# A change to a kernel

A Trainium2 kernel in Tile. Each change is traced through the code before it is run; then its result is given, and at the end why.

## The inputs

From the reference program:

~~~python
kernel_name = 'mk_adj_resnorm_d2_adj_512_b29884'
def setup_inputs(seed: int = 0):
    np.random.seed(seed)
    _w = jnp.asarray
    def _rec_inputs():
        import jax
        import jax.numpy as jnp
        _gk = jax.random.key(seed)
        x = -0.0005207 + 1.001 * jax.random.normal(jax.random.fold_in(_gk, 1), (4096, 512), jnp.float32)
        _a = jax.random.bernoulli(jax.random.fold_in(_gk, 2), 0.0078125, (4096, 4096))
        _af = _a.astype(jnp.float32)
        adj = _af
        return x, adj
    x, adj = _rec_inputs()
    def _L0_gnn_setup():
        import jax, jax.numpy as jnp
        import numpy as np
        N = 4096
        IN = 512
        D = 128
        H = 4
        SLOPE = 0.2
        NEG = -1e+30
        key = jax.random.key(seed)
        ks = jax.random.split(key, 8)
        stdv = 1.0 / np.sqrt(H * D)
        inputs = jax.random.normal(ks[0], (N, IN), jnp.float32)
        adjacency = jax.random.randint(ks[1], (N, N), 0, 2).astype(jnp.float32)
        weight = jax.random.uniform(ks[2], (IN, H * D), jnp.float32, -stdv, stdv)
        weight_u = jax.random.uniform(ks[3], (H, D, 1), jnp.float32, -1.0, 1.0)
        weight_v = jax.random.uniform(ks[4], (H, D, 1), jnp.float32, -1.0, 1.0)
        bias = jax.random.uniform(ks[5], (1, H * D), jnp.float32, -stdv, stdv)
        proj_w = jax.random.normal(ks[6], (IN, H * D), jnp.float32) * 0.02
        proj_b = jnp.zeros((H * D,), jnp.float32)
        return {'inputs': inputs, 'adjacency': adjacency, 'weight': weight, 'weight_u': weight_u, 'weight_v': weight_v, 'bias': bias, 'proj_w': proj_w, 'proj_b': proj_b}
    _L0_gnn_all = _L0_gnn_setup()
    _L0_gnn_in = {k: v for k, v in _L0_gnn_all.items() if k in ('weight', 'weight_u', 'weight_v', 'bias', 'proj_w', 'proj_b', )}
    del _L0_gnn_all
    def _L1_gnn_setup():
        import jax, jax.numpy as jnp
        import numpy as np
        N = 4096
        INPUT_DIM = 512
        KEY_DIM = 64
        OUT_DIM = 512
        N_HEADS = 8
        IDENTITY_BIAS = 0.01
        MASK_VAL = 1e+16
        def _xavier(key, shape, gain=np.sqrt(2.0)):
            std = gain * np.sqrt(2.0 / (shape[-2] + shape[-1]))
            return jax.random.normal(key, shape, dtype=jnp.float32) * np.float32(std)
        key = jax.random.key(seed)
        kx, ka, kk, kq, kv, ko = jax.random.split(key, 6)
        node_matrix = jax.random.normal(kx, (N, INPUT_DIM), dtype=jnp.float32)
        adjacency_matrix = jax.random.bernoulli(ka, 0.01, (N, N)).astype(jnp.float32)
        Wks = _xavier(kk, (N_HEADS, INPUT_DIM, KEY_DIM))
        Wqs = _xavier(kq, (N_HEADS, INPUT_DIM, KEY_DIM))
        Wvs = _xavier(kv, (N_HEADS, INPUT_DIM, KEY_DIM))
        Wo = _xavier(ko, (N_HEADS, KEY_DIM, OUT_DIM))
        return {'node_matrix': node_matrix, 'adjacency_matrix': adjacency_matrix, 'Wks': Wks, 'Wqs': Wqs, 'Wvs': Wvs, 'Wo': Wo}
    _L1_gnn_all = _L1_gnn_setup()
    _L1_gnn_in = {k: v for k, v in _L1_gnn_all.items() if k in ('Wks', 'Wqs', 'Wvs', 'Wo', )}
    del _L1_gnn_all
    return {
        "x": x,
        "adj": adj,
        "L0_gnn_weight": _L0_gnn_in["weight"],
        "L0_gnn_weight_u": _L0_gnn_in["weight_u"],
        "L0_gnn_weight_v": _L0_gnn_in["weight_v"],
        "L0_gnn_bias": _L0_gnn_in["bias"],
        "L0_gnn_proj_w": _L0_gnn_in["proj_w"],
        "L0_gnn_proj_b": _L0_gnn_in["proj_b"],
        "L1_gnn_Wks": _L1_gnn_in["Wks"],
        "L1_gnn_Wqs": _L1_gnn_in["Wqs"],
        "L1_gnn_Wvs": _L1_gnn_in["Wvs"],
        "L1_gnn_Wo": _L1_gnn_in["Wo"],
    }
~~~

## The kernel

This version passes the check below. Parts that the changes do not touch are left out, as marked.

~~~python
from contextlib import ExitStack
import concourse.bass as bass
import concourse.tile as tile
from concourse import mybir
from concourse.masks import make_identity
from concourse._compat import with_exitstack
F32 = mybir.dt.float32
BF16 = mybir.dt.bfloat16
I32 = mybir.dt.int32
F8 = mybir.dt.float8e4
AF = mybir.ActivationFunctionType
ALU = mybir.AluOpType
AX = mybir.AxisListType
DRAM = bass.MemoryType.DRAM
PSUM = bass.MemoryType.PSUM
P = 128
# ... lines 17 to 29 left out
    def at(self, steps, fn):
        self.todo.append((self.n + steps, fn))
    def step(self):
        self.n += 1
        due = [fn for n, fn in self.todo if n <= self.n]
        self.todo = [(n, fn) for n, fn in self.todo if n > self.n]
        for fn in due:
            fn()
# ... lines 38 to 57 left out
):
    nc = tc.nc
    N, D = x.shape
    H0, D0, _ = weight_u.shape
    H1, _, KD = wks.shape
    NT = N // P
    NG = NT // 4
    KC = D // P
    PW = 1024
    NP = N // PW
    BT = PW // P
    LA = 6
    HP = P // KD
    const = ctx.enter_context(tc.tile_pool(name="gconst", bufs=1))
    small = ctx.enter_context(tc.tile_pool(name="gsmall", bufs=3))
    dram = ctx.enter_context(tc.tile_pool(name="gdram", bufs=1, space=DRAM))
    ident = const.tile([P, P], F32, name="ident")
# ... lines 75 to 77 left out
    base_d = [dram.tile([P, D], F32, name=f"base_d{i}") for i in range(NT)]
# ... lines 79 to 82 left out
    def on_all_partitions(src, n):
        return bass.AP(tensor=src.tensor, offset=src.offset, ap=[[0, P], [1, n]])
# ... lines 85 to 167 left out
    with tc.tile_pool(name="l0", bufs=1) as l0:
# ... lines 169 to 171 left out
        with tc.tile_pool(name="l0s", bufs=2) as sp, \
                tc.tile_pool(name="l0sp", bufs=2, space=PSUM) as ps:
            w_sb = sp.tile([P, KC, D], F32, name="w_sb", bufs=1)
            pw_sb = sp.tile([P, KC, D], F32, name="pw_sb", bufs=1)
            uv = sp.tile([P, 2, D], F32, name="uv", bufs=1)
            bb = sp.tile([P, 2, D], F32, name="bb", bufs=1)
            xs = {}
            def load_x(g):
                xs[g] = sp.tile([P, 4, D], F32, name="x_sb")
                nc.sync.dma_start(xs[g], rows(x, g))
# ... lines 182 to 189 left out
            for g in range(NG):
                if g + 1 < NG:
                    load_x(g + 1)
                xg = xs.pop(g)
                xT = sp.tile([P, KC, 4 * P], F32, name="xT")
                transpose_group(xT, xg, ps, "t_ps")
                f1 = sp.tile([P, 4, H0], F32, name="f1")
                for t in range(4):
                    i = 4 * g + t
                    s_ps = ps.tile([P, D], F32, name="s_ps")
# ... lines 200 to 202 left out
                    b_ps = ps.tile([P, D], F32, name="b_ps")
# ... lines 204 to 207 left out
                    for k, f in ((0, f1[:, t, :]), (1, f2[:, i, :])):
                        prod = sp.tile([P, H0, D0], F32, name="prod")
# ... lines 210 to 212 left out
                    base = sp.tile([P, D], F32, name="base")
# ... lines 214 to 223 left out
        with tc.tile_pool(name="l0w", bufs=2) as wp, \
                tc.tile_pool(name="l0r", bufs=LA + 2) as ring, \
                tc.tile_pool(name="l0p", bufs=1, space=PSUM) as ps:
# ... lines 227 to 231 left out
            def front0(i, h, c, z, m):
# ... lines 233 to 238 left out
                nc.scalar.activation(z, f1_b[:, h, c * PW:(c + 1) * PW], AF.Identity,
                                     bias=f2[:, i, h:h + 1], scale=1.0)
# ... lines 241 to 261 left out
    with tc.tile_pool(name="l1", bufs=1) as l1:
# ... lines 263 to 266 left out
        with tc.tile_pool(name="l1s", bufs=2) as sp, \
                tc.tile_pool(name="l1sp", bufs=2, space=PSUM) as ps:
# ... lines 269 to 281 left out
            for g in range(NG):
                if g + 1 < NG:
                    load_x1(g + 1)
                xT = sp.tile([P, KC, 4 * P], F32, name="x1T", bufs=1)
# ... lines 286 to 305 left out
        with tc.tile_pool(name="l1w", bufs=2) as wp, \
                tc.tile_pool(name="l1r", bufs=LA + 2) as ring, \
                tc.tile_pool(name="l1p", bufs=1, space=PSUM) as ps:
# ... lines 309 to 326 left out
            def front1(i, h, c, z, m):
# ... lines 328 to 337 left out
                s_ps = ps.tile([P, PW], F32, name="s_ps", bufs=2)
# ... lines 339 to 348 left out
            def finish1(i, o, nm, sums):
# ... lines 350 to 355 left out
                for c in range(KC):
                    nc.tensor.transpose(t_ps[:, c, :], flat[:, c * P:(c + 1) * P], ident)
                oT = wp.tile([P, KC, P], F32, name="oT", bufs=1)
# ... lines 359 to 363 left out
                y = x1t.pop(i)
# ... lines 365 to 367 left out
            attention(H1, KD, v, front1, finish1, ring, wp, ps,
                      lambda k: "vector" if k % 2 else "scalar")
@with_exitstack
def tile_gat_then_masked_attention(
# ... lines 372 to 375 left out
    weight: bass.AP,
    weight_u: bass.AP,
    weight_v: bass.AP,
    bias: bass.AP,
    proj_w: bass.AP,
    proj_b: bass.AP,
# ... lines 382 to 386 left out
):
    nc = tc.nc
    N, D = x.shape
    H0, D0, _ = weight_u.shape
    H1, _, KD = wks.shape
    NT = N // P
    G = 512
    NG = N // G
    GT = G // P
    KC = D // P
    HP = P // KD
    NP1 = H1 // HP
    CH = 8
    NCH = NT // CH
    W0 = D0 + 1
    W = 1024
    NW = N // W
    WT = W // P
    CJ = 4
    NCJ = NT // CJ
# ... lines 407 to 412 stand in the diff
    small = main.enter_context(tc.tile_pool(name="small", bufs=6))
    dram = main.enter_context(tc.tile_pool(name="dram", bufs=1, space=DRAM))
    ident = const.tile([P, P], F32, name="ident")
    make_identity(nc, ident)
    minus_half = const.tile([P, 1], F32, name="minus_half")
    nc.gpsimd.memset(minus_half, -0.5)
    ones = const.tile([P, KD], F32, name="ones")
# ... lines 420 to 426 stand in the diff
    adj_d = [[dram.tile([W, CJ * P], BF16, name=f"adj_d{w}_{c}") for c in range(NCJ)]
             for w in range(NW)]
    adjT_d = [[dram.tile([P, CJ, W], F8, name=f"adjT_d{w}_{c}") for c in range(NCJ)]
              for w in range(NW)]
    x1T_d = [dram.tile([P, KC, G], F32, name=f"x1T_d{g}") for g in range(NG)]
    k_d = [[dram.tile([P, 2, G], F32, name=f"k_d{m}_{c}") for c in range(NCH)]
           for m in range(NP1)]
    v_d = [[dram.tile([P, CH, P], F32, name=f"v_d{m}_{c}") for c in range(NCH)]
           for m in range(NP1)]
    q_d = [[dram.tile([P, G], F32, name=f"q_d{m}_{g}") for g in range(NG)]
           for m in range(NP1)]
    def on_all_partitions(src, n):
        return bass.AP(tensor=src.tensor, offset=src.offset, ap=[[0, P], [1, n]])
    def normal_factors(y):
# ... lines 441 to 445 left out
        nc.gpsimd.tensor_scalar(ve, mv[:, 1:2], EPS, None, op0=ALU.add)
        rs = small.tile([P, 1], F32, name="bn_rs")
        nc.gpsimd.tensor_tensor(rs, ve, minus_half, op=ALU.pow)
        nb = small.tile([P, 1], F32, name="bn_nb")
        nc.gpsimd.tensor_tensor(nb, mv[:, 0:1], rs, op=ALU.mult)
        nc.gpsimd.tensor_scalar(nb, nb, -1.0, None, op0=ALU.mult)
        return rs, nb
    def all_in_range():
# ... lines 454 to 458 left out
        nc.vector.tensor_reduce(ends[:, 0:1], total, AX.X, ALU.add)
        nc.vector.tensor_reduce(ends[:, 1:2], most, AX.X, ALU.add)
        for n, (value, limit, op) in enumerate((
# ... lines 462 to 468 left out
    def wait_by_tile(name, bufs, **kw):
        return tc.tile_pool(name=name, bufs=bufs, reuse_waits="tile", **kw)
    span = const.tile([P, NG, 4], F32, name="span")
    counted = const.tile([1, 1], I32, name="counted")
    right = main.enter_context(ExitStack())
    xp = right.enter_context(tc.tile_pool(name="xp", bufs=2, space=PSUM, side="right"))
    later = Later()
    order = (2, 3, 4, 5, 1, 6, 7)
    of_weights = {1: ((0, 0), (1, 1), ALU.add), 2: ((1, 0), (1, 1), ALU.add),
                  5: ((0, 0), (0, 1), ALU.add), 6: ((1, 0), (0, 0), ALU.subtract),
                  7: ((0, 1), (1, 1), ALU.subtract)}
    of_features = {1: ((0, 0), (1, 1), ALU.add), 3: ((0, 1), (1, 1), ALU.subtract),
                   4: ((1, 0), (0, 0), ALU.subtract), 6: ((0, 0), (0, 1), ALU.add),
                   7: ((1, 0), (1, 1), ALU.add)}
    plain_weights = {3: (0, 0), 4: (1, 1)}
    plain_features = {2: (0, 0), 5: (1, 1)}
    with tc.tile_pool(name="l0", bufs=NG) as l0, \
            tc.tile_pool(name="l0t", bufs=NCJ) as adjT_p, \
            tc.tile_pool(name="l0w", bufs=2) as wp, \
            tc.tile_pool(name="op", bufs=6, space=PSUM) as op:
        LA = 3
        fs, dj, sup, stage, adjT = {}, {}, {}, {}, {}
        fr_t, agg_t, az_t, o_t, p_t = {}, {}, {}, {}, {}
        pools = [(adjT_p, wp), None]
        passes = [(w, h) for w in range(NW) for h in range(H0)]
        steps = [(w, h, j) for w, h in passes for j in range(NT)]
        def narrow(w, c):
# ... lines 496 to 500 left out
            nc.gpsimd.dma_start(adj_d[w][c],
                                adj[w * W:(w + 1) * W, c * CJ * P:(c + 1) * CJ * P])
        def turn_in0(w, c):
            stage[w, c] = adjT_p.tile([P, CJ, W], BF16, name="stage", bufs=2)
            nc.sync.dma_start_transpose(stage[w, c], adj_d[w][c])
        def shrink(w, c, k):
            if k == 0:
                adjT[w, c] = pools[w % 2][0].tile([P, CJ, W], F8, name="adjT", bufs=NCJ)
            nc.scalar.activation(adjT[w, c][:, k, :], stage[w, c][:, k, :], AF.Copy,
# ... lines 510 to 512 left out
        def values(n, g):
            sup[n, g] = pools[n % 2][1].tile([P, GT, W0], F32, name="sup_t", bufs=NG)
            return sup[n, g]
        def load_fr(w, h):
            fr_t[w, h] = wp.tile([P, 2, W], F32, name="fr_t")
            src = fr_d[w]
            nc.sync.dma_start(
                fr_t[w, h],
                bass.AP(tensor=src.tensor, offset=src.offset + h * W,
                        ap=[[0, P], [H0 * W, 2], [1, W]]))
        def front(w, h, j):
            fr = fr_t[w, h]
            if j % 2 == 0:
                z = wp.tile([P, 2, W], F8, name="z")
                for k in range(2):
                    nc.scalar.activation(z[:, k, :], fr[:, 0, :], AF.Sign,
                                         bias=fs[j // GT][:, 0, (j + k) % GT, h:h + 1],
                                         saturate=False)
                az = wp.tile([P, 2, W], F8, name="az")
                nc.vector.tensor_tensor(
                    az.bitcast(I32), adjT[w, j // CJ][:, j % CJ:j % CJ + 2, :].bitcast(I32),
                    z.bitcast(I32), op=ALU.bitwise_and)
                az_t[w, h, j // 2] = az
            p = wp.tile([P, W], F32, name="p", bufs=LA + 1)
            nc.vector.scalar_tensor_tensor(p, fr[:, 1, :], dj[j // GT][:, j % GT, h:h + 1],
                                           az_t[w, h, j // 2][:, j % 2, :],
# ... lines 539 to 578 stand in the diff
                flat = fs[g].rearrange("p k t h -> p k (t h)")
                nc.vector.tensor_reduce(span[:, g, 0:2], flat, AX.X, ALU.max)
                nc.vector.tensor_reduce(span[:, g, 2:4], flat, AX.X, ALU.min)
                s0 = values(0, g)
                nc.gpsimd.tensor_copy(s0[:, :, D0], a[:, :, 0])
                nc.gpsimd.tensor_copy(s4[:, :, 1:, D0], a[:, :, 1:])
                for h in range(H0):
                    dst = s4[:, :, h, :] if h else s0
                    nc.gpsimd.tensor_tensor(dst[:, :, 0:D0], s4[:, :, h, 0:D0],
                                            a[:, :, h, None].to_broadcast([P, GT, D0]),
# ... lines 589 to 609 stand in the diff
                if c < NCJ - 1:
                    beside.setdefault(4 * c + 7, []).append(lambda c=c: turn_in0(0, c))
                if c < NCJ - 3:
                    for k in range(CJ):
                        beside.setdefault(4 * c + 12 + k // 2, []).append(
# ... lines 615 to 773 stand in the diff
            xTs[g] = pool.tile([P, KC, G], F32, name="xT1", bufs=2)
            nc.sync.dma_start(xTs[g], x1T_d[g])
        def block(w, m, c):
            return w.rearrange("p c h k -> p c (h k)")[:, 2 * c:2 * c + 2,
                                                       m * D // 2:(m + 1) * D // 2]
        with wait_by_tile("l0v", 2) as vp:
            pools[1] = vp, vp
            def beside_unit(w, h, j):
                n = w * H0 + h
                if n == 0:
                    for c, first in zip(range(NCJ - 3, NCJ), (LA, 3 * LA, 22)):
                        if first <= j < first + CJ:
                            shrink(0, c, j - first)
                    if j == LA + CJ:
                        turn_in0(0, NCJ - 1)
                if j == (2 * LA if n else 5 * LA) and n + 1 < len(passes):
                    w1, h1 = passes[n + 1]
                    load_fr(w1, h1)
# ... lines 792 to 797 stand in the diff
                        if u == 16 + (8 if w else 7) * c:
                            narrow(w + 1, c)
                        if u == first + step * c:
                            turn_in0(w + 1, c)
                        if u == min(first + 20 + step * c, H0 * NT - 1):
                            keep(w + 1, c)
                        if w == 0 and u == 98 + 3 * c:
                            keep(0, c)
                        for k in range(CJ):
                            if u == first + 14 + step * c + 4 * k // 3:
                                shrink(w + 1, c, k)
                elif u % 4 == 0 and NT <= u < NT + 4 * KC:
                    load_w(wk, wks, (u - NT) // 4)
                elif u == NT + 4 * KC + 16:
                    nc.vector.tensor_tensor(wk_low, block(wk, 1, 0), block(wk, 1, 1), op=ALU.add)
                elif h == H0 - 1 and j in (NT // 2, NT // 2 + CJ):
                    load_xT((j - NT // 2) // CJ)
            def finish(w, h, o):
                if h == 0:
                    agg_t[w] = turn_p.tile([P, WT, H0, D0], F32, name="agg", bufs=1)
                rinv = {}
                def invert(k):
                    width = min(BK, WT - k * BK)
                    den = small.tile([P, BK], F32, name="den")
                    nc.vector.tensor_scalar(den[:, 0:width], o[k][:, 0:width, D0], 1e-30, None,
# ... lines 823 to 825 left out
                def divide(t):
                    k, b = t // BK, t % BK
                    nc.scalar.activation(agg_t[w][:, t, h, :], o[k][:, b, 0:D0], AF.Copy,
                                         scale=rinv[k][:, b:b + 1])
                for k in range(len(o)):
                    later.at(2, lambda k=k: invert(k))
                for t in range(WT):
                    later.at(4 + t, lambda t=t: divide(t))
                    if h == H0 - 1:
                        later.at(5 + t, lambda t=t: add_base(w, t))
# ... lines 836 to 843 stand in the diff
                rs, nb = normal_factors(y)
                def normalise():
                    nc.scalar.activation(y, y, AF.Identity, bias=nb, scale=rs)
                    nc.sync.dma_start(x1_d[i], y)
                later.at(6, normalise)
                later.at(8 if w + 1 < NW else 11, lambda: turn(y, i))
            def turn(y, i):
                p = xp.tile([P, KC, P], F32, name="x_ps")
                for c in range(KC):
                    nc.tensor.transpose(p[:, c, :], y[:, c * P:(c + 1) * P], ident)
                later.at(2, lambda: turned(p, i))
            def turned(p, i):
                x1T = turn_p.tile([P, KC, P], F32, name="x1T", bufs=4)
                nc.scalar.activation(x1T, p, AF.Copy)
                nc.sync.dma_start(x1T_d[i // GT][:, :, i % GT * P:(i % GT + 1) * P], x1T)
            for n, (w, h, j) in enumerate(steps):
                if n + LA < len(steps):
                    beside_unit(*steps[n + LA])
                    front(*steps[n + LA])
                if j == 0:
                    o_t[w, h] = [op.tile([P, G], F32, name="o_ps")[:, 0:BK * W0].rearrange(
                        "p (b d) -> p b d", b=BK) for _ in range((WT + BK - 1) // BK)]
                o = o_t[w, h]
                p = p_t.pop((w, h, j))
                s = sup[w * H0 + h, j // GT][:, j % GT, :]
                for t in range(WT):
                    nc.tensor.matmul(o[t // BK][:, t % BK, :], p[:, t * P:(t + 1) * P], s,
                                     start=(j == 0 and t % BK == 0), stop=(j == NT - 1),
                                     skip_group_check=True)
                if j == NT - 1:
                    finish(w, h, o_t.pop((w, h)))
                later.step()
            for _ in range(2 + WT):
                later.step()
    with wait_by_tile("l1", 1) as l1, wait_by_tile("l1a", 2) as lp, \
# ... lines 879 to 881 left out
        kt, vt, qt, at, mdt, pt, pw, q_sum, o_t, o_sb, on_t = ({} for _ in range(11))
        def load_adjT(w, c):
            at[w, c] = lp.tile([P, CJ, W], F8, name="adjT1", bufs=NCJ + 3)
            nc.sync.dma_start(at[w, c], adjT_d[w][c])
        def mask(g, j):
            r = g * G % W
            return at[g * G // W, j // CJ][:, j % CJ, r:r + G]
        def finish_md(g, t):
            if t == 0:
                mdt[g] = lp.tile([P, GT, G], F32, name="md", bufs=1)
            nc.scalar.activation(mdt[g][:, t, :], mask(g, g * GT + t), AF.Copy)
            d = mdt[g][:, t, t * P:(t + 1) * P]
            nc.gpsimd.affine_select(out=d, in_=d, compare_op=ALU.not_equal, base=0,
# ... lines 895 to 905 left out
            s = ps.tile([P, HP, G], F32, name="s_ps")
# ... lines 907 to 915 left out
        with wait_by_tile("l1s", 2) as sp:
# ... lines 917 to 926 left out
            x_s = {i: spare().rearrange("p a b r -> p (a b r)").rearrange(
# ... lines 928 to 941 left out
            def gemm(w, sums, kind, pair, beside):
                last = kind == "v" and pair == NG // 2 - 1
# ... lines 944 to 946 left out
                sb = {i: sp.tile([P, 2 * G], F32, name=f"sb{i}", bufs=1) for i in (2, 3, 1)}
                def new():
                    return [ps.tile([P, HP, G], F32, name="s_ps").rearrange("p e r -> p (e r)")]
                def product(i, t, more=False):
                    a = block(w, *plain_weights[i]) if i in plain_weights else sums[i]
                    x = features(pair, *plain_features[i]) if i in plain_features else x_s[i]
                    for n in range(2):
                        half = t[0][:, n * G:(n + 1) * G] if len(t) == 1 else t[n]
                        if kind == "v":
                            half = half.rearrange("p (t d) -> p t d", t=2)
                            for r in range(2):
                                for c in range(2):
                                    nc.tensor.matmul(
                                        half[:, r, :],
                                        x[:, c, (2 * n + r) * P:(2 * n + r + 1) * P], a[:, c, :],
                                        start=not more and r == 0 and c == 0, stop=c == 1,
                                        skip_group_check=True)
                        else:
                            for c in range(2):
                                nc.tensor.matmul(half, a[:, c, n * P:(n + 1) * P], x[:, c, :],
                                                 start=not more and c == 0, stop=c == 1,
                                                 skip_group_check=True)
# ... lines 969 to 990 left out
                        t[i] = [xp.tile([P, GT, P], F32, name="x_ps").rearrange(
                            "p t r -> p (t r)") for _ in range(2)] if last else new()
# ... lines 993 to 1027 left out
            for pair in range(NG // 2):
# ... lines 1029 to 1031 left out
                beside = {}
# ... lines 1033 to 1046 left out
                beside = {}
# ... lines 1048 to 1056 left out
                beside = {}
# ... lines 1058 to 1072 left out
        with wait_by_tile("l1w", 2) as wp, wait_by_tile("l1o", 1, space=PSUM) as op:
# ... lines 1074 to 1165 left out
                def rest():
                    nc.scalar.activation(den, rh, AF.Copy, accum_out=most[:, n:n + 1])
                    nc.gpsimd.tensor_tensor(on_t[g][:, m, :], o_sb.pop((g, m)), r, op=ALU.mult)
# ... lines 1169 to 1194 left out
            def close1(g, t, s, wait=4):
# ... lines 1196 to 1202 left out
                later.at(wait, normalise)
# ... lines 1204 to 1209 left out
            def step(batch, extra_sum, extra_tile, wait=4):
                got = [scores(*u) for u in batch]
                if extra_tile and extra_tile not in y_t:
                    load_y(*extra_tile)
                if extra_sum or extra_tile:
                    extra = ps.tile([P, HP, G], F32, name="s_ps")
                if extra_sum:
                    half_sums(q_sum.pop(extra_sum), extra[:, 0, :])
                if extra_tile:
                    project(*extra_tile, extra[:, 1, :])
                for u, su in zip(batch, got):
                    weigh(*u, su)
                if extra_tile:
                    close1(*extra_tile, extra[:, 1, :], wait)
                if extra_sum:
                    divide(*extra_sum, extra[:, 0, :])
                for u in batch:
                    add_up(*u)
                for g, m, j in last:
                    products(g, m, j)
                for g, m, j in last:
                    if j == NT - 1:
                        o_sb[g, m] = wp.tile([P, G], F32, name="o_sb")
                        o = o_t.pop((g, m))
                        nc.scalar.activation(o_sb[g, m], o[:, 0, :], AF.Copy)
                        nc.vector.tensor_tensor(o_sb[g, m], o_sb[g, m], o[:, 1, :], op=ALU.add)
                last[:] = batch
                later.step()
# ... lines 1238 to 1250 left out
            y_ps = ps.tile([P, HP, G], F32, name="s_ps")
            den_ps = ps.tile([P, HP, G], F32, name="s_ps")
# ... lines 1253 to 1280 left out
_OUTS = [((4096, 512), 'float32')]
# ... lines 1282 to 1293 left out
    for i, (shape, dtype) in enumerate(_OUTS):
# ... lines 1295 to 1299 left out
    got = tuple(r.results[0][f"out_{i}_dram"] for i in range(len(_OUTS)))
    return got[0]
~~~

## The check

Each version is built for the chip and then run in the instruction-level simulator with its race detector on. The run must end, and the outputs must be finite and agree with the reference within bounds. A version can fail by a data race, a semaphore race, a deadlock, NaN or inf, wrong values, a read of memory that it has not written, or a refusal by the build. The simulator fills memory that was never written with NaN and refuses most reads of bytes that still belong to an earlier tile. Tile gives a tile its slot at its first write; tiles of one tag take their slots in the order in which the code first writes them, while other ready work may be reordered; a deadlock over slots is found when the kernel is built.

## Change 1, to the kernel above

~~~diff
--- before.py
+++ after.py
@@ -407,6 +407,10 @@
     BK = 3
     MS = 64
     MA = 32
+    SQ = 32
+    NQ = P // SQ
+    HG = G // 2
+    HD = D // 2
     ctx.enter_context(tc.manual_schedule())
     main = ctx.enter_context(ExitStack())
     const = main.enter_context(tc.tile_pool(name="const", bufs=1))
@@ -420,7 +424,7 @@
     nc.gpsimd.memset(ones, 1.0)
     most = const.tile([P, NG * NP1], F32, name="most")
     total = const.tile([P, NG * NP1], F32, name="total")
-    base_d = [dram.tile([P, D], F32, name=f"base_d{i}") for i in range(NT)]
+    base_d = [dram.tile([P, GT, D], F32, name=f"base_d{g}") for g in range(NG)]
     x1_d = [dram.tile([P, D], F32, name=f"x1_d{i}") for i in range(NT)]
     sup_d = [dram.tile([P, NT, W0], F32, name=f"sup_d{h}") for h in range(H0)]
     fr_d = [dram.tile([2, H0, W], F32, name=f"fr_d{w}") for w in range(NW)]
@@ -539,40 +543,43 @@
                                            op0=ALU.max, op1=ALU.mult)
             p_t[w, h, j] = p
         with tc.tile_pool(name="l0s", bufs=2) as sp:
-            w_sb = [sp.tile([P, D], F32, name=f"w_sb{c}", bufs=1) for c in range(KC)]
-            pw_sb = [sp.tile([P, D], F32, name=f"pw_sb{c}", bufs=1) for c in range(KC)]
+            w_sb, pw_sb = (sp.tile([P, KC, D], F32, name=n, bufs=1) for n in ("w_sb", "pw_sb"))
             uv = sp.tile([P, 2, D], F32, name="uv", bufs=1)
-            bb = sp.tile([P, 2, D], F32, name="bb", bufs=1)
-            xs = {}
-            def load_x(g):
-                for t in range(GT):
-                    i = g * GT + t
-                    xs[i] = sp.tile([P, D], F32, name="x_sb", bufs=3 * GT)
-                    nc.sync.dma_start(xs[i], x[i * P:(i + 1) * P, :])
-            load_x(0)
-            for c in range(KC):
-                nc.sync.dma_start(w_sb[c], weight[c * P:(c + 1) * P, :])
-            for c in range(KC):
-                nc.sync.dma_start(pw_sb[c], proj_w[c * P:(c + 1) * P, :])
+            ys, xTs = {}, {}
+            def load_x(g, halves=1):
+                ys[g] = sp.tile([P, G // SQ, P], F32, name="y_sb", bufs=3)
+                nb = G // SQ // halves
+                for n in range(halves):
+                    r0 = g * G + n * nb * SQ
+                    for a in range(NQ):
+                        nc.sync.dma_start(
+                            ys[g][a * SQ:(a + 1) * SQ, n * nb:(n + 1) * nb, :],
+                            x[r0:r0 + nb * SQ, a * P:(a + 1) * P].rearrange(
+                                "(b r) f -> r b f", r=SQ))
+                    yield
+            def load_w0(dst, src, c):
+                for a in range(NQ):
+                    f = a * P + 2 * c * SQ
+                    nc.sync.dma_start(
+                        dst[a * SQ:(a + 1) * SQ, 2 * c:2 * c + 2, :],
+                        src[f:f + 2 * SQ, :].rearrange("(k r) d -> r k d", r=SQ))
+            halves = load_x(0, 2)
+            next(halves)
+            load_w0(w_sb, weight, 0)
+            next(halves)
+            load_w0(w_sb, weight, 1)
+            for c in range(2):
+                load_w0(pw_sb, proj_w, c)
             nc.sync.dma_start(uv[:, 0, :], on_all_partitions(weight_u, D))
             nc.sync.dma_start(uv[:, 1, :], on_all_partitions(weight_v, D))
-            nc.sync.dma_start(bb[:, 0, :], on_all_partitions(bias, D))
-            nc.sync.dma_start(bb[:, 1, :], on_all_partitions(proj_b, D))
-            load_x(1)
-            sums_of_w = wp.tile([P, 2, W], F32, name="fr_t").rearrange("p k r -> p (k r)")
-            last_fr = sums_of_w[:, 3 * D:4 * D]
+            list(load_x(1))
             def factors(g, s4):
                 t0, t1 = g * GT, (g + 1) * GT
                 a = sp.tile([P, GT, H0], F32, name="aj")
                 nc.scalar.activation(a, fs[g][:, 0], AF.Exp)
                 dj[g] = l0.tile([P, GT, H0], F32, name="dj")
                 nc.scalar.activation(dj[g], fs[g][:, 0], AF.Exp, scale=SLOPE - 1.0)
-                end = g == NG - 1
-                n = 2 * H0 * GT
-                if end:
-                    fr = last_fr[:, 0:n].rearrange("p (k h t) -> p k h t", k=2, h=H0)
-                else:
-                    fr = sp.tile([P, 2, H0, GT], F32, name="fr")
+                fr = sp.tile([P, 2, H0, GT], F32, name="fr")
                 src = fs[g][:, 1].rearrange("p t h -> p h t")
                 nc.scalar.activation(fr[:, 0], src, AF.Copy)
                 nc.scalar.activation(fr[:, 1], src, AF.Exp, scale=1.0 - SLOPE)
@@ -589,21 +596,18 @@
                                             op=ALU.mult)
                     nc.sync.dma_start(sup_d[h][:, t0:t1, :], dst)
                 def rest():
-                    if end:
-                        p = xp.tile([P, GT, P], F32, name="x_ps")[0:n, 0, :]
-                    else:
-                        p = op.tile([P, G], F32, name="o_ps")[0:n, 0:P]
-                    nc.tensor.transpose(p, fr.rearrange("p k h t -> p (k h t)"), ident)
-                    if end:
-                        row = last_fr[0:n, P:2 * P]
-                    else:
-                        row = sp.tile([n, P], F32, name="fr_row")
-                    nc.vector.tensor_copy(row, p)
+                    n = 2 * H0 * GT
+                    row = sp.tile([P, n], F32, name="fr_row")
+                    nc.vector.transpose(row, fr.rearrange("p k h t -> p (k h t)"))
                     r0 = g * G % W
-                    nc.sync.dma_start(
-                        fr_d[g * G // W][:, :, r0:r0 + G].rearrange(
-                            "k h (t r) -> (k h) t r", r=P), row)
-                later.at(9 if end else 3, rest)
+                    dst = fr_d[g * G // W][:, :, r0:r0 + G].rearrange(
+                        "k h (t a r) -> a (k h) t r", a=NQ, r=SQ)
+                    for q in range(NQ):
+                        nc.sync.dma_start(dst[q], row[q * SQ:(q + 1) * SQ, :])
+                if g + 1 < NG:
+                    later.at(1, rest)
+                else:
+                    rest()
             beside = {}
             for c in range(NCJ):
                 beside.setdefault(4 * c + 1, []).append(lambda c=c: narrow(0, c))
@@ -615,159 +619,179 @@
                             lambda c=c, k=k: shrink(0, c, k))
             beside.setdefault(NT // 2, []).append(lambda: load_fr(0, 0))
             beside.setdefault(NT - 2, []).append(lambda: [front(*u) for u in steps[0:LA]])
-            xTs = {}
-            def turn_x(g, c):
-                if c == 0:
+            def turn_x(g, c, n=0, halves=1):
+                if c == 0 and n == 0:
                     xTs[g] = sp.tile([P, KC, G], F32, name="xT")
-                if g == 0:
-                    p = op.tile([P, G], F32, name="o_ps").rearrange("p (t r) -> p t r", t=GT)
-                else:
-                    p = xp.tile([P, GT, P], F32, name="x_ps")
-                for t in range(GT):
-                    nc.tensor.transpose(p[:, t, :], xs[g * GT + t][:, c * P:(c + 1) * P], ident)
-                dst = xTs[g][:, c, :]
-                if c % 2:
-                    nc.vector.tensor_copy(dst, p.rearrange("p t r -> p (t r)"))
-                else:
-                    nc.scalar.activation(dst, p.rearrange("p t r -> p (t r)"), AF.Copy)
-            w_s = sums_of_w.rearrange("p (s c e) -> p s c e", c=2, e=D // 2)
-            w_s = {i: w_s[:, n] for n, i in enumerate((2, 5, 1))}
-            def w_block(m, c):
-                return [w_sb[2 * c + k][:, m * D // 2:(m + 1) * D // 2] for k in range(2)]
-            def combine_w(i):
-                a, c, op = of_weights[i]
-                dst = [w_s[i][:, k] for k in range(2)] if i in w_s else w_block(*a)
-                for k in range(2):
-                    nc.gpsimd.tensor_tensor(dst[k], w_block(*a)[k], w_block(*c)[k], op=op)
-            def w_of(i):
-                if i in w_s:
-                    return [w_s[i][:, k] for k in range(2)]
-                return w_block(*(plain_weights[i] if i in plain_weights else of_weights[i][0]))
-            def x_block(xT, c, n):
-                return xT[:, 2 * c:2 * c + 2, n * G // 2:(n + 1) * G // 2]
+                nb = G // SQ // halves
+                nc.vector.transpose(
+                    xTs[g][:, c, n * nb * SQ:(n + 1) * nb * SQ].rearrange(
+                        "p (b r) -> p b r", r=SQ),
+                    ys[g][:, n * nb:(n + 1) * nb, c * SQ:(c + 1) * SQ])
+            spare_w = wp.tile([P, 2, W], F32, name="fr_t").rearrange(
+                "p k (s e) -> p (k s) e", s=2).rearrange("p s (c e) -> p s c e", c=2)
+            more_w = sp.tile([P, 2, 2, HD], F32, name="more_w", bufs=1)
+            def w_block(w, c, m):
+                return w[:, 2 * c:2 * c + 2, m * HD:(m + 1) * HD]
+            sums_w = {"s": (spare_w[:, 0], spare_w[:, 1], w_block(w_sb, 0, 1), spare_w[:, 2]),
+                      "b": (spare_w[:, 3], more_w[:, 0], w_block(pw_sb, 0, 1), more_w[:, 1])}
+            def combine_w(engine, kind):
+                w = w_sb if kind == "s" else pw_sb
+                t1, t2, t3, t4 = sums_w[kind]
+                for dst, a, b in ((t1, w_block(w, 0, 1), w_block(w, 0, 0)),
+                                  (t2, w_block(w, 1, 1), t1),
+                                  (t3, w_block(w, 1, 1), w_block(w, 0, 1)),
+                                  (t4, w_block(w, 1, 0), t2)):
+                    engine.tensor_tensor(dst, a, b, op=ALU.subtract)
+            def w_of(kind, i):
+                w = w_sb if kind == "s" else pw_sb
+                if i in (1, 2, 3):
+                    return w_block(w, *{1: (0, 0), 2: (1, 0), 3: (1, 1)}[i])
+                return sums_w[kind][{5: 0, 6: 1, 7: 2, 4: 3}[i]]
+            def x_block(g, n, c):
+                return xTs[g][:, 2 * c:2 * c + 2, n * HG:(n + 1) * HG]
             x_s, sb = {}, {}
             def room(tag):
+                if tag == "y_sb":
+                    return sp.tile([P, G // SQ, P], F32, name="y_sb", bufs=3).rearrange(
+                        "p b f -> p (b f)").rearrange("p (s c r) -> p s c r", s=4, c=2)
                 if tag == "p":
-                    return wp.tile([P, 2, 2, G // 2], F32, name="p", bufs=LA + 1)
-                if tag == "x_sb":
-                    return sp.tile([P, D], F32, name="x_sb", bufs=3 * GT)
+                    return wp.tile([P, 2, 2, HG], F32, name="p", bufs=LA + 1)
                 return wp.tile([P, D], F32, name=tag)
-            def combine_x(g):
-                names = (3, 4, 1, 6, 7)
-                if g == NG - 1:
-                    got = [room("x_sb").rearrange("p (c r) -> p c r", c=2) for _ in names]
-                    sb.update({i: room("x_sb") for i in (2, 3, 1)})
+            def combine_x(g, i):
+                s = x_s.setdefault(g, {})
+                if not s:
+                    if g == NG - 1:
+                        places = room("y_sb")
+                        s.update({k: places[:, k] for k in range(4)})
+                    else:
+                        for k in (0, 2):
+                            place = room("p")
+                            s.update({k: place[:, 0], k + 1: place[:, 1]})
+                if i == 0:
+                    nc.vector.tensor_tensor(s[0], x_block(g, 1, 0), x_block(g, 1, 1), op=ALU.add)
+                elif i == 1:
+                    nc.vector.tensor_tensor(s[1], s[0], x_block(g, 0, 0), op=ALU.subtract)
+                elif i == 2:
+                    nc.gpsimd.tensor_tensor(s[2], x_block(g, 0, 0), x_block(g, 1, 0),
+                                            op=ALU.subtract)
                 else:
-                    got = [t[:, n] for t in [room("p") for _ in range(3)] for n in range(2)]
-                    sb.update({i: room(tag) for i, tag in ((2, "z"), (3, "z"), (1, "az"))})
-                for i, dst in zip(names, got):
-                    a, c, op = of_features[i]
-                    nc.vector.tensor_tensor(dst, x_block(xTs[g], *a), x_block(xTs[g], *c), op=op)
-                    x_s[i] = dst
-            def s_block(s4, name):
-                m, n = int(name[0]) - 1, int(name[1]) - 1
-                return s4[:, 2 * n:2 * n + 2, 2 * m:2 * m + 2, 0:D0]
-            def as_block(t):
-                return t.rearrange("p (t h d) -> p t h d", t=2, h=2)
-            def dots(g, s4, t, hs):
+                    nc.gpsimd.tensor_tensor(s[3], x_block(g, 0, 1), s[1], op=ALU.subtract)
+            def x_of(g, i):
+                if i in (1, 2, 4):
+                    return x_block(g, *{1: (0, 0), 2: (0, 1), 4: (1, 1)}[i])
+                return x_s[g][{5: 0, 6: 1, 7: 2, 3: 3}[i]]
+            def dots(g, s4, n, m):
+                t, hs = slice(2 * n, 2 * n + 2), slice(2 * m, 2 * m + 2)
                 for k in range(2):
                     prod = sp.tile([P, D], F32, name="prod").rearrange(
-                        "p (t h d) -> p t h d", t=t.stop - t.start, d=D0)
+                        "p (t h d) -> p t h d", t=2, d=D0)
                     u = uv[:, k, :].rearrange("p (h d) -> p h d", h=H0)[:, None, hs, :]
-                    nc.vector.tensor_tensor(prod, s4[:, t, hs, 0:D0],
-                                            u.to_broadcast(list(prod.shape)), op=ALU.mult)
+                    engine = nc.vector if k else nc.gpsimd
+                    engine.tensor_tensor(prod, s4[:, t, hs, 0:D0],
+                                         u.to_broadcast(list(prod.shape)), op=ALU.mult)
                     nc.vector.tensor_reduce(fs[g][:, k, t, hs], prod, AX.X, ALU.add)
-            tiles = {}
-            def block_product(g, s4, xT, i):
-                if i in (1, 2, 3, 6):
-                    tiles[i] = op.tile([P, G], F32, name="o_ps")
-                else:
-                    tiles[i] = tiles[{4: 2, 5: 3, 7: 1}[i]]
-                out = tiles[i]
-                more = i in (4, 5, 7)
-                xb = x_block(xT, *plain_features[i]) if i in plain_features else x_s[i]
-                wb = w_of(i)
+            tiles, base = {}, {}
+            def block_of(kind, s4, n, m):
+                if kind == "s":
+                    return s4[:, 2 * n:2 * n + 2, 2 * m:2 * m + 2, 0:D0]
+                return base[n][:, :, m * HD:(m + 1) * HD]
+            def as_block(t, kind):
+                if kind == "s":
+                    return t.rearrange("p (t h d) -> p t h d", t=2, d=D0)
+                return t.rearrange("p (t d) -> p t d", t=2)
+            def product(g, s4, kind, i):
+                if i in (1, 5, 6):
+                    tiles[kind, i] = op.tile([P, G], F32, name="o_ps")
+                elif i == 7:
+                    tiles[kind, i] = xp.tile([P, GT, P], F32, name="x_ps").rearrange(
+                        "p t r -> p (t r)")
+                out = tiles[kind, {2: 1, 3: 5, 4: 7}.get(i, i)]
+                more = i in (2, 3, 4)
+                xb, wb = x_of(g, i), w_of(kind, i)
                 for t in range(2):
                     for c in range(2):
-                        nc.tensor.matmul(out[:, t * D // 2:(t + 1) * D // 2],
-                                         xb[:, c, t * P:(t + 1) * P], wb[c],
-                                         start=not more and t == 0 and c == 0, stop=c == 1,
-                                         skip_group_check=True)
-                if i in (1, 2, 3):
-                    nc.scalar.activation(sb[i], out, AF.Copy)
-                if i == 3:
-                    nc.gpsimd.tensor_tensor(sb[3], sb[3], sb[2], op=ALU.subtract)
-                elif i in (4, 5):
-                    nc.scalar.activation(s_block(s4, "21" if i == 4 else "12"), as_block(out),
-                                         AF.Copy)
-                    if i == 5:
-                        nc.gpsimd.tensor_tensor(as_block(sb[2]), s_block(s4, "21"),
-                                                s_block(s4, "12"), op=ALU.subtract)
-                elif i == 1:
-                    nc.gpsimd.tensor_tensor(sb[1], sb[1], sb[3], op=ALU.add)
-                    nc.gpsimd.tensor_tensor(sb[2], sb[2], sb[3], op=ALU.add)
-                elif i in (6, 7):
-                    nc.vector.tensor_tensor(s_block(s4, "22" if i == 6 else "11"),
-                                            as_block(out), as_block(sb[1 if i == 6 else 2]),
+                        nc.tensor.matmul(out[:, t * HD:(t + 1) * HD], xb[:, c, t * P:(t + 1) * P],
+                                         wb[:, c, :], start=not more and t == 0 and c == 0,
+                                         stop=c == 1, skip_group_check=True)
+                if i == 1:
+                    if kind == "b":
+                        for n in range(2):
+                            base[n] = sp.tile([P, 2, D], F32, name="base", bufs=2)
+                    elif g == NG - 1:
+                        places = room("y_sb").rearrange("p s c r -> p s (c r)")
+                        sb.update({("s", 1): places[:, 0], ("s", 5): places[:, 1],
+                                   ("b", 1): places[:, 2], ("b", 5): places[:, 3]})
+                    else:
+                        sb.update({("s", 1): room("z"), ("s", 5): room("z"),
+                                   ("b", 1): room("az"), ("b", 5): room("az")})
+                u2, p5 = sb[kind, 1], sb[kind, 5]
+                last = block_of(kind, s4, 1, 1)
+                if i in (1, 5):
+                    nc.scalar.activation(sb[kind, i], out, AF.Copy)
+                elif i == 2:
+                    nc.scalar.activation(block_of(kind, s4, 0, 0), as_block(out, kind), AF.Copy)
+                elif i == 6:
+                    nc.vector.tensor_tensor(u2, out, u2, op=ALU.add)
+                elif i == 7:
+                    nc.vector.tensor_tensor(last, as_block(out, kind), as_block(u2, kind),
                                             op=ALU.add)
-                if i in (4, 5, 6, 7):
-                    m, n = {4: (1, 0), 5: (0, 1), 6: (1, 1), 7: (0, 0)}[i]
-                    dots(g, s4, slice(2 * n, 2 * n + 2), slice(2 * m, 2 * m + 2))
-            for c in range(KC):
-                turn_x(0, c)
+                    nc.gpsimd.tensor_tensor(last, last, as_block(p5, kind), op=ALU.add)
+                else:
+                    n, m = (0, 1) if i == 3 else (1, 0)
+                    nc.vector.tensor_tensor(block_of(kind, s4, n, m), as_block(out, kind),
+                                            as_block(u2, kind), op=ALU.add)
+                if i in (2, 3, 4, 7):
+                    n, m = {2: (0, 0), 3: (0, 1), 4: (1, 0), 7: (1, 1)}[i]
+                    if kind == "s":
+                        dots(g, s4, n, m)
+                    elif i in (3, 4):
+                        nc.sync.dma_start(base_d[g][:, 2 * n:2 * n + 2, :], base[n])
+            for n in range(2):
+                for c in range(KC):
+                    turn_x(0, c, n, 2)
+            for i in range(4):
+                combine_x(0, i)
+            combine_w(nc.vector, "s")
+            for a in range(NQ):
+                q = slice(a * SQ, (a + 1) * SQ)
+                for c in range(KC):
+                    f = a * P + c * SQ
+                    d = pw_sb[q, c, f:f + SQ]
+                    nc.gpsimd.tensor_tensor(d, d, ident[q, q], op=ALU.add)
+            combine_w(nc.gpsimd, "b")
+            usual = [(k, i) for i in (1, 5, 2, 6, 7, 3, 4) for k in ("s", "b")]
+            begin = [("s", 1), ("s", 5), ("s", 2), ("s", 6), ("b", 1), ("s", 7), ("b", 5),
+                     ("s", 3), ("b", 2), ("s", 4), ("b", 6), ("b", 7), ("b", 3), ("b", 4)]
             for g in range(NG):
-                xg = [xs[g * GT + t] for t in range(GT)]
-                xT = xTs[g]
-                if g:
-                    combine_x(g)
-                else:
-                    nc.gpsimd.tensor_add(bb[:, 0, :], bb[:, 0, :], bb[:, 1, :])
-                for t in range(GT):
-                    nc.gpsimd.tensor_tensor(xg[t], xg[t], bb[:, 0, :], op=ALU.add)
-                if g == 0:
-                    for i in (2, 5, 1):
-                        combine_w(i)
                 fs[g] = l0.tile([P, 2, GT, H0], F32, name="f")
                 s4 = sp.tile([P, GT, H0, W0], F32, name="s4")
-                for t in range(GT):
-                    i = g * GT + t
-                    if t == 1 and g + 2 < NG:
-                        load_x(g + 2)
-                    for fn in beside.get(i, []):
-                        fn()
-                    if g:
-                        for n in ((2,), (3, 4), (5, 1), (6, 7))[t]:
-                            block_product(g, s4, xT, n)
-                    else:
-                        s_ps = op.tile([P, G], F32, name="o_ps")
-                        for c in range(KC):
-                            nc.tensor.matmul(s_ps, xT[:, c, t * P:(t + 1) * P], w_sb[c],
-                                             start=(c == 0), stop=(c == KC - 1))
-                    if g + 1 < NG and t == GT - 1:
-                        turn_x(g + 1, t)
-                    b_ps = op.tile([P, G], F32, name="o_ps")
-                    for c in range(KC):
-                        nc.tensor.matmul(b_ps, xT[:, c, t * P:(t + 1) * P], pw_sb[c],
-                                         start=(c == 0), stop=(c == KC - 1))
-                    if g + 1 < NG and t < GT - 1:
-                        turn_x(g + 1, t)
-                    if g == 0:
-                        nc.scalar.activation(s4[:, t, :, 0:D0],
-                                             s_ps.rearrange("p (h d) -> p h d", h=H0), AF.Copy)
-                        dots(g, s4, slice(t, t + 1), slice(0, H0))
-                    base = sp.tile([P, D], F32, name="base", bufs=4)
-                    nc.vector.tensor_tensor(base, b_ps, xg[t], op=ALU.add)
-                    nc.sync.dma_start(base_d[i], base)
-                    later.step()
-                if g == 0:
-                    combine_w(6)
-                    combine_w(7)
+                for k, (kind, i) in enumerate(usual if g else begin):
+                    if k in (0, 3, 6, 9):
+                        t = (0, 3, 6, 9).index(k)
+                        if t == 1 and g + 2 < NG:
+                            list(load_x(g + 2))
+                        for fn in beside.get(g * GT + t, []):
+                            fn()
+                        if g + 1 < NG:
+                            turn_x(g + 1, t)
+                    product(g, s4, kind, i)
+                    if g + 1 < NG and k >= 10:
+                        combine_x(g + 1, k - 10)
+                    if k in (3, 7, 10, 13):
+                        later.step()
                 xTs.pop(g)
-                factors(g, s4)
+                x_s.pop(g)
+                if g + 1 < NG:
+                    later.at(1, lambda g=g, s4=s4: factors(g, s4))
+                else:
+                    factors(g, s4)
         turn_p = right.enter_context(wait_by_tile("turn", 2, side="right"))
         wk = turn_p.tile([P, KC, H1, KD], F32, name="wk", bufs=1)
         wk_low = turn_p.tile([P, KC // 2, D // 2], F32, name="wk_low", bufs=1)
         xTs = {}
+        bb = turn_p.tile([P, KC, P], F32, name="x1T", bufs=4).rearrange("p c r -> p (c r)")
+        nc.sync.dma_start(bb, on_all_partitions(bias, D))
+        nc.gpsimd.dma_start(bb, on_all_partitions(proj_b, D), accum_op=ALU.add)
         def load_w(dst, src, c):
             nc.sync.dma_start(dst[:, c], src[:, c * P:(c + 1) * P, :].rearrange("h p k -> p h k"))
         def load_xT(g, pool=turn_p):
@@ -792,6 +816,9 @@
                     for g in range(NG):
                         nc.sync.dma_start(values(n + 1, g), sup_d[h1][:, g * GT:(g + 1) * GT, :])
                 u = h * NT + j
+                if n == 0 and j >= 6 and j % 3 == 0 and (j - 6) // 3 < NG:
+                    nc.gpsimd.dma_start(base_d[(j - 6) // 3],
+                                        bb[:, None, :].to_broadcast([P, GT, D]), accum_op=ALU.add)
                 if w + 1 < NW:
                     for c in range(NCJ):
                         first, step = (44, 9) if w else (52, 8)
@@ -836,8 +863,9 @@
                         later.at(12 + (3 * t // 2 if w + 1 < NW else 2 * t),
                                  lambda t=t: close(w, t))
             def add_base(w, t):
+                i = w * WT + t
                 nc.gpsimd.dma_start(agg_t[w][:, t].rearrange("p h d -> p (h d)"),
-                                    base_d[w * WT + t], accum_op=ALU.add)
+                                    base_d[i // GT][:, i % GT, :], accum_op=ALU.add)
             def close(w, t):
                 i = w * WT + t
                 y = agg_t[w][:, t].rearrange("p h d -> p (h d)")
~~~

### Trace

1. The diff in order.
- Constants: SQ=32, NQ=4, HG=256, HD=256.
- `base_d` becomes 8 DRAM tiles `[P, 4, D]`.
- `w_sb`/`pw_sb` become `[P, KC, D]`; `x_sb` becomes `y_sb` `[P, 16, 128]` with 3 bufs; features are permuted over partitions.
- `factors`: `fr` is turned by `nc.vector.transpose` and four DMAs write `fr_d`; `last_fr` goes.
- `turn_x` moves from TensorE to VectorE.
- Both GEMMs now run in seven-product forms in every group (`sums_w`, `combine_x`, `product`), with tiles on tags `fr_t`, `more_w`, `p`, `z`, `az`, `y_sb`, `o_ps`, `x_ps`, `base`.
- The residual x enters as an identity added to `pw_sb`.
- Biases: `bb` in tag `x1T`, then accumulated into `base_d` in pass 0.
- `add_base` indexes `base_d[i // GT][:, i % GT, :]`.

2. Feature layout. `ys[a*32+r, b, f] = x[512g+32b+r, 128a+f]`. The transpose turns each 32×32 block, so `xT[a*32+f', c, 32b+r]` holds feature 128a+32c+f'. `load_w0` puts source row 128a+(2c+k)·32+r at partition a*32+r, index 2c+k. For a=3, c=1, k=1, r=31 that is row 511 on both sides. The contraction pairs agree. Slices are `[32, nb, 128]` and `[32, 2, 512]` on both sides of the DMAs. The Trainium skill (VectorE page) gives DVE transpose as independent 32×32 blocks, SBUF to SBUF, which is just what is used.

3. Does the generator leave part of x unread from DRAM? `load_x(0, 2)` gets two `next` calls: the first allocates and loads b 0..7, the second b 8..15 from r0=256. Other groups go through `list(...)`. All bytes of `y_sb` are written. `turn_x(0, c, n, 2)` first runs with n=0, c=0, which allocates `xT`.

4. Residual. `d = pw_sb[q, c, f:f+SQ]` with f=128a+32c; partition a*32+r holds row f+r, and `ident[q, q]` adds one at column f+r. That gives x·(pw+I) with each diagonal entry once: 16 blocks of 32 cover 512. Both inputs start in the same quadrant. `combine_w(nc.gpsimd, "b")` comes later in the code and reads the changed bytes.

5. Algebra. T1=B12−B11, T2=B22−T1, T3=B22−B12 written over B12, and the fourth is B21−T2. B12 is last read by T1 and T3 itself, and `w_of` reads only (0,0), (1,0), (1,1). S1=A21+A22, S2=S1−A11, S3=A11−A21, S4=A12−S2.
- C11 = P1+P2, accumulated in one bank.
- u2 = P6+P1.
- C22 = P7+u2+P5.
- C12 = P5+P3+u2.
- C21 = P7+A22(B21−T2)+u2.
All four are the Winograd results. The blocks (n, m) written are (0,0), (1,1), (0,1), (1,0), and each follows its formula.

6. PSUM bits. A tile fills one 2 KiB bank. For i=1, 5, 6, 7 only t=0, c=0 has `start`; t=1, c=0 finds clear bits and overwrites; i=2, 3, 4 add onto set bits. The PSUM page states these semantics and that VectorE/ScalarE accesses do not alter the bits. Does P2 spoil P1's copy? `nc.scalar.activation(sb[kind, i], out, AF.Copy)` is traced before product 2, so the write has a tracked dependency on that read. The bank is not restarted between.

7. PSUM slots. Per group six `o_ps` tiles (s/b × 1, 5, 6) on six bufs and two `x_ps` tiles on two. Group g+1's first tile takes the slot of an s1 whose last read is product 2 of group g. The last `x_ps` readers are products 4, traced before the next 7. `rest` no longer borrows a bank. No cycle appears.

8. `y_sb` slots, 3. y0..y7 have indices 0..7; y7, loaded in g=5, takes y4's slot, last read in g=3. `x_s` of g=7 (index 8) is written from k=10 in g=6, on y5's slot, last read in g=4. `sb` of g=7 (index 9) takes y6's slot, last read in g=5. View sizes: 2048 = 4·2·256. Closed.

9. Tags `p`, `z`, `az`. `x_s` takes two `p` tiles per group for g=0..6, indices 0..13, on four slots. `front` at beside 30 (g=7, k=6) takes 14, 15, 16: slots of groups 5, 5 and 6, whose readers are done. `z` and `az` take two per group until g=6, so `front`'s tiles take slots whose readers are traced. In both orders ("s", 1) precedes every use of `sb`, and ("b", 1) creates `base` before ("b", 2). The first writes follow the order of creation.

10. `fr_t` has two bufs: `spare_w` holds one through g=7, and `load_fr(0, 0)` at 16 takes the other. The third comes only in the passes, after the last `w_of` read. Closed.

11. `base` store. Row pair 0 is stored at i=3, after blocks (0,0) and (0,1); pair 1 at i=4, after (1,1) and (1,0). Output rows are tokens 256n+128t+p, index 2n+t, matching `base_d[i // GT][:, i % GT, :]`.

12. Deferred `factors`. Each group has four `later.step()` calls, after k=3, 7, 10, 13. Group 6's `factors` runs at k=3 of g=7 and its `rest` at k=7; group 7 runs both at once. Nothing touches `sp` after its close. `s4` has two bufs, and group g's is last used in `factors`, after k=3 of g+1, before g+1's own is first written at k=4. `fr_d[0]` is complete in g=2, before the load in g=4. The row: n=32, `row[q*32+(k h t), r]`, destination token 128t+32q+r. Correct. `front` at 30 reads only `fs[0]` and `dj[0]`.

13. Biases. `bb` gets bias by the sync DMA, then proj_b by a GpSimd accumulate; the DMA page requires the earlier completion to be waited for, and Tile tracks the overlapping write. In pass 0, j=6, 9, ..., 27 gives g=0..7, each once; `beside_unit` starts at j=3, so none is missed. The destination names each element once; a source may broadcast. `add_base` of w=0 comes after all H0 passes and reads tracked tiles. `bb` is released before `turned` needs its fourth `x1T`.

14. Space. `l0s` loses `bb` 4096 B, gains `more_w` 4096 B, `y_sb` is 24576 B as `x_sb` was, `base` 8192 B in both, and `fr_row` shrinks. No growth.

15. Operand legality. Each VectorE add has at most one PSUM input: `out` beside `u2`. GpSimd touches SBUF only, including `last` with `p5` and its half of `prod`. Accumulating DMAs are on GpSimd, as the DMA page requires.

16. Weighing. No certain or possible fault was met. The riskiest access is the accumulating DMA into `base_d` between the plain stores and `add_base`, closed by `if n == 0 and j >= 6 and j % 3 == 0` covering eight groups of tracked tiles. Remaining doubt lies in the builder's handling of a three-dimensional vector transpose. The forecast is that the version passes.

Verdict before the run: it passes the check (chance of passing: 83 in 100).

### Result

The version passed the check. It also gave the right result on a Trainium2 chip.

## Why change 1 passed

A near version read memory that it had not written, or went out of bounds:

~~~text
RuntimeError: Attempt to read data for sbuf tensor xT_358 (id: 25) accessed memory that's partially uninitialized
~~~

From that version to this one:

~~~diff
--- before.py
+++ after.py
@@ -767,6 +767,6 @@
                 s4 = sp.tile([P, GT, H0, W0], F32, name="s4")
                 for k, (kind, i) in enumerate(usual if g else begin):
-                    if k in (0, 4, 8, 11):
-                        t = (0, 4, 8, 11).index(k)
+                    if k in (0, 3, 6, 9):
+                        t = (0, 3, 6, 9).index(k)
                         if t == 1 and g + 2 < NG:
                             list(load_x(g + 2))
~~~

The tightest order in the change is between turning the next group's features and summing them. `turn_x(g + 1, t)` writes chunk t of `xTs[g + 1]`. `combine_x(g + 1, k - 10)` starts at k=10, and its first sum reads `x_block(g, 1, 0)` and `x_block(g, 1, 1)`, chunks 0 to 3 together.

With `if k in (0, 3, 6, 9):` the four turns come at k=0, 3, 6 and 9. Chunk 3 is therefore written before the call at k=10 reads it. The `combine_x` call also stands after the turn inside one trip.

The near version had `(0, 4, 8, 11)`. At k=10 only chunks 0, 1 and 2 were written, and chunk 3 came at k=11. Its message, a read of `xT_358` that is "partially uninitialized", fits that. The message does not name the reader; likely it is the first vector add of `combine_x(1, 0)`, in g=0.

The rule is the checker's: most reads, a vector add's among them, must find bytes already written under that tile. Tile derives dependencies from the code's order, so a read traced before the write has no edge that makes it wait for the later write. Group 0 is safe separately: all eight half turns are traced before its four `combine_x` calls.

The trace in hindsight. The forecast was right, but no step made the check that decides the case. Step 8 names "from k=10 in g=6" for `x_s` and tests only slots; it never asks whether chunk 3 of `xT` is turned by then. Step 16 puts the greatest risk in `base_d` instead.

Step 12 is false in "`front` at 30 reads only `fs[0]` and `dj[0]`": it also reads `fr_t[0, 0]` and `adjT[0, 0]`.

The pass settles step 16's doubt about the three-dimensional vector transpose: it built, and the result was also right on the chip. The other recounted numbers hold, including the `y_sb` and `p` slots and the 24576 and 8192 bytes.

To carry over. When a software-pipelined loop prepares the next group's tile in pieces and also starts consuming that tile in the same loop, list the trip of each piece's write and of the first read that spans all pieces, and check that the last write is traced first.
